# A change to a kernel

A Trainium2 kernel in raw Bass. Each change is traced through the code before it is run; then its result is given, and at the end why.

## The inputs

From the reference program:

~~~python
kernel_name = 'mk_conv_attn_hybrid_d2_conv_nchw256_r4_12e807'
~~~

The reference program's inputs, by name, type and shape:

~~~text
x: float32 [4, 64, 16, 16]
L0_conv_w1: float32 [16, 64]
L0_conv_gamma: float32 [16]
L0_conv_beta: float32 [16]
L0_conv_mean: float32 [16]
L0_conv_var: float32 [16]
L0_conv_w2: float32 [196, 16]
L0_conv_b2: float32 [196]
L0_conv_wp: float32 [64, 64]
L1_attn_Wq: float32 [64, 512]
L1_attn_Wk: float32 [64, 512]
L1_attn_Wv: float32 [64, 512]
L1_attn_Wo: float32 [512, 64]
L1_ffn_Wr: float32 [64, 8]
L1_ffn_br: float32 [8]
L1_ffn_W1: float32 [8, 64, 128]
L1_ffn_b1: float32 [8, 128]
L1_ffn_W2: float32 [8, 128, 64]
L1_ffn_b2: float32 [8, 64]
L1_ffn_gamma: float32 [64]
L1_ffn_beta: float32 [64]
~~~

## The kernel

This version passes the check below. Parts that the changes do not touch are left out, as marked.

~~~python
from contextlib import ExitStack
import concourse.bass as bass
from concourse import mybir
F32 = mybir.dt.float32
BF16 = mybir.dt.bfloat16
U32 = mybir.dt.uint32
ALU = mybir.AluOpType
ACT = mybir.ActivationFunctionType
AX = mybir.AxisListType
P = 128
B, C, H, W = 4, 64, 16, 16
HW = H * W
BH = B // 2
TOK = P
NS = HW // TOK
NT = BH * NS * 2
NQ = BH * NS
K = 7
PAD = K // 2
GC = 16
G = C // GC
CR = C // 4
QUAD = 32
GPAIR = QUAD // GC
HP = H // 2
# ... lines 26 to 35 left out
HEADS = 8
EXP = 8
FF = 128
TOPK = 2
CAPACITY = -(-B * HW * 5 // (4 * EXP))
EPS = 1e-5
BANK = 512
NBANK = 8
F_BN, F_MASK, F_W1, F_PICK = 0, 4, 6, 6 + 2 * CR
F_GROUP = F_PICK + 4 * CR
F_END = F_GROUP + P
C_ID, C_BLK, C_MEAN = 0, P, 2 * P
C_ROW = C_MEAN + 1
# ... lines 49 to 77 stand in the diff
    with ExitStack() as ctx:
        def sb(name, shape, dt=F32):
            return ctx.enter_context(nc.sbuf_tensor(name, shape, dt))
        def sem(name):
            return ctx.enter_context(nc.semaphore(name))
        consts = sb("consts", [P, C_END])
        ident = consts[:, C_ID:C_ID + P]
        blk = consts[:, C_BLK:C_BLK + P]
        front = sb("front", [P, F_END])
        bnv = front[:, F_BN:F_BN + 4]
        mask = front[:, F_MASK:F_MASK + 2]
# ... lines 89 to 94 stand in the diff
        offs_of = consts[0:B, C_OFFS:C_OFFS + B * TOPK]
        blk_row = consts[0:C, C_ROW:C_ROW + C]
        ones = sb("ones", [P, P])
        eps = sb("eps", [P, 1])
        zeros = sb("zeros", [P, BANK], BF16)
        bn_t = sb("bn_t", [P, 7])
        w2r = sb("w2r", [P, G * K * K])
        w2a = sb("w2a", [P, G * K * K], BF16)
        w2d = sb("w2d", [P, G * K * K])
# ... lines 104 to 109 stand in the diff
        wo = sb("wo", [P, HH, C])
        wr = sb("wr", [P, EXP])
        br = sb("br", [1, EXP])
# ... lines 113 to 124 left out
        taps = sb("taps", [P, G, 1 + len(EDGES), TAPS], BF16)
        yf = sb("yf", [P, WB, 2, BH * HP])
        yr = sb("yr", [P, 2, WB, 2, BH * HP])
# ... lines 128 to 135 stand in the diff
        gq = sb("gq", [P, BH, HEADS, C])
        ac = sb("ac", [P, HEADS, BH, C])
        asq = sb("asq", [P, HEADS, BH, C])
        gm = sb("gm", [P, BH, HEADS, 2])
        rsq = sb("rsq", [C, HEADS, BH, 2])
# ... lines 141 to 143 left out
        wqs = sb("wqs", [P, HEADS])
        wqm = sb("wqm", [P, HEADS])
        wqc = sb("wqc", [P, HEADS * C])
# ... lines 147 to 152 left out
        t2 = sb("t2", [P, NT, C])
        t2T = sb("t2T", [P, BH, HW])
        f = sb("f", [P, NT, C])
        fT = sb("fT", [P, BH, HW])
# ... lines 157 to 172 left out
        h = sb("h", [P, B, TOPK, HW])
        fb = sb("fb", [P, NT, C])
        u = sb("u", [P, NT, C])
        n = sb("n", [P, NT, C])
        res = sb("res", [P, BH, HW])
# ... lines 178 to 184 stand in the diff
        read_o = sem("psum_sums_read_by_scalar")
        v_seq = sem("vector_steps")
        dma = {k: sem("loaded_" + k) for k in ("const", "x", "xg", "front", "w2", "wp", "wq", "wk", "wv", "wo", "wr", "w_ffn", "fb1", "fb2", "gb", "br")}
        stored = sem("stored")
        const = {k: sem("made_" + k) for k in ("wk", "wks", "taps", "gram", "m", "xp", "ones", "eps", "zeros", "bias_rows")}
# ... lines 190 to 196 stand in the diff
            "bn_scale_shift", "reduction_parts", "w2_first", "w2_rest", "w2_second", "group_scales", "score_sums")}
        block = ctx.enter_context(nc.Block())
        def wait_chunk(eng, name):
            eng.wait_ge(written, INDEX[name] + 1)
        def wait_read(eng, name):
            j = INDEX[name]
            eng.wait_ge({"V": read_v, "A": read_a, "O": read_o}[CHUNKS[j][1]], reads_until(j))
        def involution_reads(eng, copy, names, read):
            for name in names:
                wait_chunk(eng, name)
                src = bank(name)
                i = int(name[1:])
                if name[0] == "x":
                    t_, q = divmod(4 * i, HP)
                    copy(xw[:, t_, q:q + 4, :], src).then_inc(read, 1)
                else:
# ... lines 213 to 227 stand in the diff
                skip_runtime_bounds_check_because="pick keeps the low three bits only, so it is below EXP")[1]
        def first_layer(eng, b, copied, bias):
            t_, l = divmod(b, 2)
            r = slice(l * C, (l + 1) * C)
            mine = choice(eng, b)
            for k in range(TOPK):
                eng.tensor_copy(w1s[r, t_, k, :].unsqueeze(1), fw1[r, bass.ds(mine[k], 1), :]).then_inc(copied, 1)
            if l:
                eng.wait_ge(copied, TOPK * (t_ + 1))
            for k in range(TOPK):
                eng.tensor_copy(b1s[:, b, k:k + 1], fb1T[:, bass.ds(mine[k], 1)]).then_inc(bias, 1)
            return mine
        def second_layer(eng, b, mine, scaled):
            for k in range(TOPK):
                eng.tensor_scalar(w2s[:, b, k, :].unsqueeze(1), fw2[:, bass.ds(mine[k], 1), :], gate[:, b, k:k + 1], None, ALU.mult).then_inc(scaled, 1)
# ... lines 243 to 251 left out
        def _(sp):
# ... lines 253 to 275 left out
        def _(pool):
# ... lines 277 to 287 left out
            pool.wait_ge(made["tap_parts"], 1)
            pool.wait_ge(const["taps"], 2)
# ... lines 290 to 294 left out
            pool.tensor_scalar(wkm[:, :, :], wks[:, :, :], 1.0 / C, None, ALU.mult).then_inc(made["wkm"], 1)
            pool.wait_ge(made["wkm"], 1)
            for l in range(2):
# ... lines 298 to 308 stand in the diff
            chosen = {}
            for i, b in enumerate((1, 3)):
                chosen[b] = first_layer(pool, b, made["w1s_g"], made["b1s_g"])
                pool.wait_ge(made["b1s_g"], TOPK * (i + 1))
            for i, b in enumerate((1, 3)):
                for k in range(TOPK):
                    pool.tensor_copy(w2c_g[:, i, k, :].unsqueeze(1), fw2[:, bass.ds(chosen[b][k], 1), :]).then_inc(made["w2c_g"], 1)
            wait_read(pool, "gates")
            pool.wait_ge(made["w2c_g"], 2 * TOPK)
            for i, b in enumerate((1, 3)):
                pool.tensor_tensor(w2s[:, b, :, :], w2c_g[:, i, :, :], gate[:, b, :].unsqueeze(2).to_broadcast([P, TOPK, C]), ALU.mult).then_inc(made["w2s_g"], 1)
            pool.wait_ge(dma["fb2"], 16)
            pool.wait_ge(made["f"], NQ)
            pool.wait_ge(made["f_g"], NQ)
            for i in range(BH):
                b = 2 * i + 1
                for k in range(TOPK):
                    pool.tensor_copy(b2t[:, k, :].unsqueeze(1), fb2[:, bass.ds(chosen[b][k], 1), :]).then_inc(made["bias_parts"], 1)
# ... lines 327 to 329 left out
                pool.tensor_tensor(b2s[:, b, :], b2t[:, 0, :], b2t[:, 1, :], ALU.add).then_inc(made["b2s_g"], 1)
                pool.wait_ge(made["b2s_g"], i + 1)
                pool.wait_ge(made["b2s"], i + 1)
                pool.tensor_tensor(fb[:, 4 * i:4 * i + 4, :].rearrange("p (s l) c -> p s (l c)", s=NS), f[:, 4 * i:4 * i + 4, :].rearrange("p (s l) c -> p s (l c)", s=NS),
                                   b2s[:, 2 * i:2 * i + 2, :].rearrange("p l c -> p (l c)").unsqueeze(1).to_broadcast([P, NS, P]), ALU.add).then_inc(made["residual_bias"], 1)
        @block.scalar
        def _(act):
            act.dma_start(xg[:, :], d["x"].rearrange("b (g r) h w -> (b g) (r h w)", r=2)).then_inc(dma["xg"], 16)
            act.dma_start(consts[:, :], d["consts"]).then_inc(dma["const"], 16)
            act.preload_act_table(ACT.Sqrt)
            def copy(dst, src):
                return act.activation(dst, src, ACT.Copy)
            def root(k, i):
                _, mv, sd, _ = norms[k]
                act.wait_ge(made[k + "_var"], i + 1)
                act.activation(sd[:, 2 * i:2 * i + 2], mv[:, 2 * i:2 * i + 2, 1], ACT.Sqrt, bias=eps[:, :]).then_inc(made[k + "_std"], 1)
            def apply(k, dst, src, i):
                _, _, sd, nb = norms[k]
# ... lines 348 to 356 stand in the diff
            act.wait_ge(const["eps"], 1)
            act.wait_ge(dma["front"], 16)
            act.activation(bn_t[:, 0:1], bnv[:, 3:4], ACT.Sqrt, bias=eps[:, :]).then_inc(made["bn_std"], 1)
            act.wait_ge(made["channel_moments"], 1)
            act.activation(gd[:, 0:1], gmv[:, 1:2], ACT.Sqrt, bias=eps[:, :]).then_inc(made["group_deviations"], 1)
            act.wait_ge(dma["w2"], 16)
            copy(w2a[:, :], w2r[:, :]).then_inc(made["w2_first"], 1)
            act.wait_ge(made["w2_rest"], 1)
            copy(w2b[:, :], w2d[:, :]).then_inc(made["w2_second"], 1)
            act.wait_ge(made["bn_scale_shift"], 1)
            wait_chunk(act, "y")
            act.activation(yf[:, :, :, :], bank("y").rearrange("p (o v) -> p o v", v=P)[:, 0, :].rearrange("p (q r w) -> p w r q", r=2, w=WB), ACT.Relu,
                           bias=bn_t[:, 5:6], scale=bn_t[:, 6:7]).then_inc(read_a, 1)
            act.wait_ge(made["tap_parts"], 1)
# ... lines 371 to 408 stand in the diff
            root("f", 1)
            root("f", 2)
            apply("f", f, t2, 0)
            root("f", 3)
            apply("f", f, t2, 1)
# ... lines 414 to 418 left out
            act.activation(t2T[:, :, :], bank("t2T"), ACT.Identity, bias=gb[:, 1:2]).then_inc(read_a, 1)
            wait_read(act, "logits")
            act.activation(rt[:, 0, :], bank("logits")[0:B, 0:EXP], ACT.Exp, bias=rs[:, 0:1], accum_out=rs[:, 1:2]).then_inc(made["exp_first"], 1)
            wait_chunk(act, "fT")
            copy(fT[:, :, :], bank("fT")).then_inc(read_a, 1)
            act.wait_ge(made["scaled_first_softmax"], 1)
            act.activation(rt[:, 2, :], rt[:, 1, :], ACT.Exp, accum_out=rs[:, 3:4]).then_inc(made["exp_second"], 1)
# ... lines 426 to 445 left out
        def _(dve):
# ... lines 447 to 466 left out
            def stats(k, src, i):
                for j in (2 * i, 2 * i + 1):
                    ins = dve.bn_stats(norms[k][0][:, j, :], src[:, j, :])
                mark(ins)
                counted[k, i] = steps[0]
            def moments(k, i):
                st, mv, _, _ = norms[k]
                dve.wait_ge(v_seq, counted[k, i])
                dve.bn_aggr(mv[:, 2 * i, :], st[:, 2 * i, :])
                dve.bn_aggr(mv[:, 2 * i + 1, :], st[:, 2 * i + 1, :]).then_inc(made[k + "_var"], 1)
            def invert(k, i):
                sd = norms[k][2][:, 2 * i:2 * i + 2]
                dve.wait_ge(made[k + "_std"], i + 1)
                dve.reciprocal(sd, sd).then_inc(made[k + "_rs"], 1)
            def shift(k, i):
                _, mv, sd, nb = norms[k]
                j = 2 * i + 1
                dve.wait_ge(made[k + "_var"], i + 1)
                dve.wait_ge(made[k + "_rs"], i + 1)
                dve.scalar_tensor_tensor(nb[:, i:i + 1], mv[:, j, 0:1], -1.0, sd[:, j:j + 1], ALU.mult, ALU.mult).then_inc(made[k + "_nb"], 1)
            def apply(k, dst, src, i, tiles=1):
                _, mv, sd, _ = norms[k]
                dve.wait_ge(made[k + "_var"], i + 1)
                dve.wait_ge(made[k + "_rs"], i + 1)
                for j in range(2 * i, 2 * i + tiles):
                    ins = dve.tensor_scalar(dst[:, j, :], src[:, j, :], mv[:, j, 0:1], sd[:, j:j + 1], ALU.subtract, ALU.mult)
                ins.then_inc(made[k], 1)
# ... lines 494 to 523 left out
            for i in range(BH):
                wait_chunk(dve, f"gn{i}")
                dve.tensor_scalar(xp[:, i, PAD:PAD + H, :], x[:, i, :].rearrange("p (h w) -> p h w", h=H),
                                  bank(f"gn{i}")[:, 0:1], bank(f"gn{i}")[:, 1:2], ALU.subtract, ALU.mult).then_inc(read_v, 1)
# ... lines 528 to 533 left out
            dve.wait_ge(const["taps"], 2)
            dve.scalar_tensor_tensor(w2c[:, :, :, :].rearrange("p g i j -> p (g i j)"), w2b[:, :], mask[:, 1:2], w2d[:, :], ALU.mult, ALU.add).then_inc(made["tap_parts"], 1)
            dve.wait_ge(made["tap_parts"], 1)
            at = TAP0 - PAD
            dve.tensor_copy(taps[:, :, 0, at:at + K * W].rearrange("p g (i j) -> p g i j", j=W)[:, :, :, 0:K], w2c[:, :, :, :]).then_inc(made["taps"], 1)
            flat_y, flat_r = yf[:, :, :, :].rearrange("p w r q -> p (w r q)"), yr[:, :, :, :, :].rearrange("p k w r q -> p k (w r q)")
            wait_read(dve, "y")
            dve.tensor_tensor(flat_r[:, 0, :], flat_y, high_half(flat_y), ALU.subtract).then_inc(made["reduction_parts"], 1)
            dve.wait_ge(made["reduction_parts"], 1)
            dve.tensor_tensor(flat_r[:, 1, :], flat_r[:, 0, :], high_half(flat_r[:, 0, :]), ALU.subtract).then_inc(made["reduction_parts"], 1)
# ... lines 544 to 575 stand in the diff
            dve.tensor_copy(gram[0:C, :, 0:C], gr_ps[0:C, :, 0:C]).then_inc(read_v, 1)
            wait_chunk(dve, "gq0")
            dve.tensor_copy(gq[:, :, 0:HH, :], bank("gq0").rearrange("p (t h e) -> p t h e", t=BH, h=HH)).then_inc(read_v, 1)
            wait_chunk(dve, "gm")
            dve.tensor_copy(gm[:, :, :, :], bank("gm")[:, 0:BH * HEADS * 2].rearrange("p (t h l) -> p t h l", t=BH, l=2)).then_inc(read_v, 1)
            for i in range(2):
                dve.wait_ge(made["scores_squared"], i + 1)
                dve.reduce_sum(ast[:, HH * i:HH * (i + 1), :], asq[:, HH * i:HH * (i + 1), :, :], AX.X).then_inc(made["score_sums"], 1)
            wait_read(dve, "avar")
            dve.reciprocal(ar[:, :, :], asd[:, :, :]).then_inc(made["score_deviations_inverted"], 1)
            dve.wait_ge(made["score_deviations_inverted"], 1)
            for i in range(2):
                dve.tensor_tensor(ac[:, HH * i:HH * (i + 1), :, :], bank(f"attn{i}").rearrange("p (h t e) -> p h t e", h=HH, t=BH),
# ... lines 589 to 595 stand in the diff
                dve.tensor_tensor(pv[:, i, :, :, :, :].rearrange("p l k t c -> p l (k t) c"), src[:, :, :, 0:C],
# ... lines 597 to 603 stand in the diff
                    wait_read(dve, f"o{i}")
                    stats("f", t2, i)
                elif step is apply:
                    apply("f", f, t2, i)
# ... lines 608 to 610 left out
            dve.tensor_tensor(fsm[:, :].rearrange("p (t l) -> p t l", l=2), bank("fsum")[:, 0:BH].unsqueeze(2).to_broadcast([P, BH, 2]),
                              half_of.rearrange("p (t l) -> p t l", l=2), ALU.mult).then_inc(read_v, 1)
            wait_chunk(dve, "logits")
            dve.tensor_reduce(rs[:, 0:1], bank("logits")[0:B, 0:EXP], AX.X, ALU.max, negate=True).then_inc(read_v, 1)
            dve.wait_ge(made["exp_first"], 1)
            dve.reciprocal(rs[:, 2:3], rs[:, 1:2]).then_inc(made["row_sum_inverted"], 1)
            wait_chunk(dve, "loads")
            dve.tensor_scalar(rsc[:, :], bank("loads")[0:B, 0:EXP], float(HW) / CAPACITY, 1.0, ALU.mult, ALU.max).then_inc(read_v, 1)
# ... lines 619 to 646 left out
            def result(i):
# ... lines 648 to 650 left out
                dve.scalar_tensor_tensor(res[:, i, :], bank(f"nT{i}")[:, 0:HW], gb[:, 0:1], t2T[:, i, :], ALU.mult, ALU.add).then_inc(made["result"], 1)
            for step, i in (add_output, 0), (stats, 0), (add_output, 1), (moments, 0), (stats, 1), (add_output, 2), (moments, 1), (invert, 0), (stats, 2), \
# ... lines 653 to 659 left out
                elif step is apply:
                    apply("n", n, u, i)
                else:
                    step("n", i)
            for i in range(BH):
                result(i)
# ... lines 666 to 674 stand in the diff
            def keep_warm(name, n):
                dst = begin(name)
                for _ in range(n):
                    mm(dst, zeros[:, 0:P], zeros[:, :])
            pe.wait_ge(const["zeros"], 1)
# ... lines 680 to 684 left out
            pe.wait_ge(made["group_deviations"], 1)
# ... lines 686 to 688 left out
            for t_ in range(BH):
                mm(begin(f"gn{t_}")[:, 0:2], group[t_ * C:(t_ + 1) * C, :], gs[t_ * C:(t_ + 1) * C, :]).then_inc(written, 1)
# ... lines 691 to 728 left out
            for half in range(2):
                wait_read(pe, f"ys{2 * half + 1}")
                dsts = [begin(f"w{G * half + g}") for g in range(G)]
                for g in range(G):
                    for w in range(8 * half, 8 * half + 8):
                        v = EDGES.index(w) + 1 if w in EDGES else 0
                        for r in range(2):
                            at = TAP0 - W * r - w
                            c0 = ((w - 8 * half) * 2 + r) * 2 * BH * HP
                            ins = mm(dsts[g][:, c0:c0 + 2 * BH * HP], taps[:, g, v, at:at + P], yc[:, w, r, :, :])
# ... lines 739 to 745 stand in the diff
                t_, s = divmod(i, NS)
# ... lines 747 to 782 stand in the diff
            for i in range(2):
                dst = begin(f"gq{i}")
                for t_ in range(BH):
                    ins = mm(dst[:, t_ * HH * C:(t_ + 1) * HH * C], gram[:, t_, :], wq[:, i * HH * C:(i + 1) * HH * C])
                ins.then_inc(written, 1)
# ... lines 788 to 792 left out
            ins.then_inc(written, 1)
            pe.wait_ge(made["wkc"], 2)
            for i in range(2):
                wait_read(pe, f"gq{i}")
                dst = begin(f"attn{i}")
                for q in range(HH):
# ... lines 799 to 826 stand in the diff
                dsts = [begin(f"v{i}{l}") for l in range(2)]
                for q in range(HH):
                    hd = i * HH + q
                    o = slice(hd % 2 * C, hd % 2 * C + C)
                    for t_ in range(BH):
                        c0 = (q // 2 * BH + t_) * VC
                        for l in range(2):
                            r = slice(l * C, (l + 1) * C)
                            ins = mm(dsts[l][o, c0:c0 + VC], prob[r, hd, t_, :], wvT[r, hd, :])
# ... lines 836 to 858 stand in the diff
                wait_read(pe, f"o{i}")
# ... lines 860 to 866 stand in the diff
                pe.wait_ge(made["f"], i + 1)
                pe.wait_ge(made["f_g"], i + 1)
                ins = mm(fsum_[:, t_:t_ + 1], f[:, 2 * i:2 * i + 2, :], meanw, s == 0, s == NS - 1)
                if i == NQ - 1:
                    ins.then_inc(written, 1)
                last = pe.transpose(fT_[:, i * P:(i + 1) * P], f[:, 2 * i:2 * i + 2, :], ident)
# ... lines 873 to 879 stand in the diff
            mm(dst, ones[0:1, 0:B], br[:, :], True, False)
            pe.wait_ge(dma["wr"], 32)
            wait_read(pe, "fsum")
            mm(dst, fsm[:, :], wr[:, :], False, True).then_inc(written, 1)
            dst = begin("loads")[0:B, 0:EXP]
            keep_warm("h0", WARM["logits"])
            pe.wait_ge(made["row_sum_inverted"], 1)
            wait_read(pe, "logits")
            mm(dst, rs[:, 2:3].to_broadcast([B, B]), rt[:, 0, :]).then_inc(written, 1)
# ... lines 889 to 895 left out
            wait_read(pe, "fT")
# ... lines 897 to 904 left out
            for i in range(NQ):
# ... lines 906 to 914 left out
                ins.then_inc(written, 1)
            keep_warm("nT0", WARM["norm3"])
            for i in range(BH):
# ... lines 918 to 923 left out
                ins.then_inc(written, 1)
NAMES = ["x", "L1_attn_Wq", "L1_attn_Wk", "L1_ffn_Wr", "L1_ffn_br", "L1_ffn_W1",
         "L1_ffn_W2", "L1_ffn_b2", "L1_ffn_gamma", "L1_ffn_beta"]
def shape_constants(np):
    c = np.zeros((P, C_END), np.float32)
    p = np.arange(P)
# ... lines 930 to 935 stand in the diff
        c[b, C_OFFS + TOPK * b:C_OFFS + TOPK * (b + 1)] = 0.5
    c[0:C, C_ROW:C_ROW + C] = 1.0 / C
    return c
def front_layout(np, w1, gamma, beta, mean, var, w2, b2, wp):
    f = np.zeros((P, F_END), np.float32)
# ... lines 941 to 960 left out
    wpg = np.zeros((2, GPAIR, GC * 2, GPAIR, 2, C), np.float32)
    for l in range(2):
        for half in range(2):
# ... lines 964 to 985 left out
~~~

## The check

Each version is built for the chip and then run in the instruction-level simulator with its race detector on. The run must end, and the outputs must be finite and agree with the reference within bounds. A version can fail by a data race, a semaphore race, a deadlock, NaN or inf, wrong values, a read of memory that it has not written, or a refusal by the build. The simulator fills memory that was never written with NaN and refuses most reads of bytes that still belong to an earlier tile.

## Change 1, to the kernel above

~~~diff
--- before.py
+++ after.py
@@ -49,29 +49,39 @@
 C_HALF = C_ROW + C
 C_SIGN = C_HALF + B
 C_OFFS = C_SIGN + B * TOPK
-C_END = C_OFFS + B * TOPK
+C_OWN = C_OFFS + B * TOPK
+C_CEN = C_OWN + 2 * GPAIR
+C_END = C_CEN + P
 HH = HEADS // 2
 VC = C + 1
-WARM = {"start": 7, "stats": 2, "bands": 1, "norm1": 3, "gram": 1, "scores": 1,
-        "deviations": 4, "softmax": 1, "values": 1, "m": 2, "output": 2, "norm2": 1,
+WARM = {"start": 7, "stats": 2, "bands": 1, "norm1": 1, "gram": 1, "scores": 1,
+        "deviations": 2, "softmax": 1, "values": 1, "m": 2, "output": 2, "norm2": 1,
         "logits": 2, "loads": 3, "scaled": 2, "two_best": 2, "choice": 4, "norm3": 5}
 CHUNKS = [
     ("gn0", "V"), ("gn1", "V"), ("y", "A"), ("x0", "A"), ("x1", "A"), ("x2", "A"), ("ys0", "V"), ("ys1", "V"), ("ys2", "V"), ("ys3", "V"), ("x3", "A"),
     ("w0", "V"), ("w1", "V"), ("w2", "A"), ("w3", "A"), ("w4", "V"), ("w5", "A"), ("w6", "V"), ("w7", "A"),
-    ("t0", "O"), ("t1", "O"), ("t2", "O"), ("t3", "O"), ("d0", "V"), ("d1", "V"), ("d2", "V"), ("d3", "V"),
-    ("gram", "V"), ("eT", "A"), ("gq0", "V"), ("gq1", "A"), ("gm", "V"), ("attn0", "V"), ("attn1", "V"), ("rows", "A"), ("avar", "A"),
-    ("o0", "O"), ("o1", "O"), ("v00", "V"), ("v01", "V"), ("v10", "V"), ("v11", "V"), ("m", "V"), ("o2", "O"), ("o3", "O"),
+    ("t0", "O"), ("t1", "O"), ("t2", "O"), ("t3", "O"), ("d0", "A"), ("d1", "V"), ("d2", "A"), ("d3", "V"),
+    ("gram", "V"), ("gq0", "V"), ("gq1", "A"), ("gm", "V"), ("attn0", "V"), ("attn1", "V"), ("avar", "A"), ("eT", "A"),
+    ("o0", "O"), ("o1", "O"), ("o2", "O"), ("v00", "V"), ("v01", "V"), ("v10", "V"), ("v11", "V"), ("o3", "O"), ("m", "V"),
     ("t2T", "A"), ("fsum", "V"), ("fT", "A"), ("logits", "V"), ("loads", "V"),
     ("h0", "A"), ("h1", "A"), ("gates", "V"), ("h2", "A"), ("h3", "A"), ("h4", "A"), ("h5", "A"),
     ("h6", "A"), ("h7", "A"), ("ffn0", "V"), ("ffn1", "V"), ("ffn2", "V"), ("ffn3", "V"), ("nT0", "V"), ("nT1", "V"),
 ]
 INDEX = {name: j for j, (name, _) in enumerate(CHUNKS)}
+SHARED = {"m": "v00"}
+def homes():
+    home, earlier, last, ring = {}, {}, {}, 0
+    for name, _ in CHUNKS:
+        if name in SHARED:
+            home[name] = home[SHARED[name]]
+        else:
+            home[name] = ring
+            ring = (ring + 1) % NBANK
+        earlier[name] = last.get(home[name])
+        last[home[name]] = name
+    return home, earlier
+HOME, EARLIER = homes()
 FIRST = [(t, k, l) for t in range(BH) for k in range(TOPK) for l in range(2)]
-E_ACT = [("product", 0), ("product", 1), ("read", 0), ("root", 0), ("product", 2), ("read", 1), ("apply", 0), ("root", 1),
-         ("product", 3), ("read", 2), ("apply", 1), ("root", 2), ("read", 3), ("apply", 2), ("root", 3), ("apply", 3)]
-E_DVE = [("product", 0), ("product", 1), ("stats", 0), ("moments", 0), ("product", 2), ("invert", 0), ("shift", 0), ("stats", 1),
-         ("apply", 0), ("moments", 1), ("product", 3), ("invert", 1), ("shift", 1), ("stats", 2), ("apply", 1), ("moments", 2),
-         ("invert", 2), ("shift", 2), ("stats", 3), ("apply", 2), ("moments", 3), ("invert", 3), ("shift", 3), ("apply", 3)]
 def reads_until(j):
     return sum(1 for _, r in CHUNKS[:j + 1] if r == CHUNKS[j][1])
 def build(nc, d, out):
@@ -89,6 +99,8 @@
         w1d = front[:, F_W1:F_W1 + 2 * CR]
         ypick = front[:, F_PICK:F_PICK + 4 * CR].bitcast(BF16).rearrange("p (l r) -> p l r", l=2)
         group = front[:, F_GROUP:F_GROUP + P]
+        own = consts[:, C_OWN:C_OWN + 2 * GPAIR]
+        cen = consts[:, C_CEN:C_CEN + P]
         meanw = consts[:, C_MEAN:C_MEAN + 1]
         half_of = consts[:, C_HALF:C_HALF + B]
         sign_of = consts[0:B, C_SIGN:C_SIGN + B * TOPK]
@@ -104,6 +116,9 @@
         w2b = sb("w2b", [P, G * K * K], BF16)
         w2c = sb("w2c", [P, G, K, K], BF16)
         wpg = sb("wpg", [P, GPAIR, 2, C])
+        wpx = sb("wpx", [P, GPAIR, 2, C])
+        wpm = sb("wpm", [P, 1])
+        wpc = sb("wpc", [P, GPAIR, 2, C])
         wq = sb("wq", [P, HEADS * C])
         wk = sb("wk", [P, HEADS, 2, C])
         wvT = sb("wvT", [P, HEADS, VC])
@@ -128,8 +143,13 @@
         yc = sb("yc", [P, W, 2, 2, BH * HP], BF16)
         xw = sb("xw", [P, BH, HP, P])
         wt = sb("wt", [P, 2, BH, HP, 2, G, W])
-        dsb = sb("dsb", [P, GPAIR, BH, H, W])
+        dsb = sb("dsb", [P, NQ, GPAIR, P])
         t = sb("t", [P, NT, C])
+        tq = sb("tq", [P, NT, C])
+        ss = sb("ss", [P, NT])
+        ev = sb("ev", [P, NT])
+        evr = sb("evr", [P, NT])
+        ts = sb("ts", [P, NT, C])
         e = sb("e", [P, NT, C])
         eT = sb("eT", [P, BH, HW])
         gram = sb("gram", [P, BH, P])
@@ -178,7 +198,7 @@
         norms = {k: (sb(k + "_st", [P, NT, 6]), sb(k + "_mv", [P, NT, 2]), sb(k + "_sd", [P, NT]), sb(k + "_nb", [P, NQ])) for k in "efn"}
         ps = ctx.enter_context(nc.psum_tensor("ps", [P, NBANK, BANK], F32))
         def bank(name):
-            return ps[:, INDEX[name] % NBANK, :]
+            return ps[:, HOME[name], :]
         written = sem("psum_written")
         read_v = sem("psum_read_by_vector")
         read_a = sem("psum_read_by_scalar")
@@ -190,7 +210,8 @@
         made = {k: sem("done_" + k) for k in (
             "taps", "e", "wqs", "wks", "wqm", "wkm", "wqc", "wkc", "prob", "f", "gate", "w1s", "w1s_g", "w2s", "w2s_g", "b1s", "b1s_g", "b2s", "b2s_g", "bias_parts", "w2c_g", "n", "bn_std", "e_g", "e_nb", "attn_in", "f_g", "n_g",
             "e_rs", "f_rs", "n_rs", "f_nb", "n_nb", "attn_out", "e_var", "e_std", "f_var", "f_std", "n_var", "n_std", "result",
-            "tap_parts", "score_deviations_inverted", "row_sums_inverted", "residual_bias", "values_weighted", "group_variances", "group_deviations", "products_read_by_scalar",
+            "tap_parts", "score_deviations_inverted", "row_sums_inverted", "residual_bias", "values_weighted", "group_variances", "group_deviations", "projection_means", "projection_centred", "squares_summed", "input_stats", "centred_inputs", "input_variances", "input_roots", "e_inverse",
+            "scaled_by_scalar", "scaled_by_vector", "scaled_by_pool", "row_parts", "row_parts_squared",
             "gram_read_by_scalar", "scores_squared", "score_deviations", "m_read_by_scalar",
             "exp_first", "row_sum_inverted", "scaled_first_softmax", "two_best", "exp_second", "gate_difference", "gate_tanh",
             "gate_rows", "choice", "channel_moments",
@@ -213,15 +234,10 @@
                     g, w0 = i % G, 8 * (i // G)
                     copy(wt[:, :, :, :, :, g, w0:w0 + 8].rearrange("p l t q r w -> p (l t q) r w"),
                          src.rearrange("p (w r q) -> p q r w", w=8, r=2)).then_inc(read, 1)
-        def read_product(eng, copy, i, quads, done):
-            t_, s = divmod(i, NS)
+        def read_product(eng, copy, i, read):
             wait_chunk(eng, f"d{i}")
-            for q in quads:
-                r = slice(q * QUAD, (q + 1) * QUAD)
-                g = q * GPAIR % G
-                ins = copy(dsb[r, :, t_, 8 * s:8 * s + 8, :].rearrange("p g h w -> p h g w"),
-                           bank(f"d{i}")[r, :].rearrange("p (h g w) -> p h g w", h=8, g=G)[:, :, g:g + GPAIR, :])
-            ins.then_inc(done, 1)
+            copy(dsb[:, i, :, :].rearrange("p g (h w) -> p g h w", h=8),
+                 bank(f"d{i}")[:, 0:2 * P].rearrange("p (h g w) -> p g h w", h=8, g=GPAIR)).then_inc(read, 1)
         def choice(eng, b):
             return nc.values_load_multi_w_load_instructions(
                 pick[b:b + 1, :], engines=[eng.engine], min_val=0, max_val=EXP - 1,
@@ -298,11 +314,21 @@
                 half = slice(l * C, (l + 1) * C)
                 pool.tensor_tensor(wk[half, :, l, :], wk[half, :, l, :], wkm[half, :, l].unsqueeze(2).to_broadcast([C, HEADS, C]), ALU.subtract).then_inc(made["wkc"], 1)
             pool.wait_ge(made["wkc"], 2)
+            for i in range(NQ - 1):
+                j = 2 * i + 1
+                pool.wait_ge(made["centred_inputs"], i + 1)
+                pool.wait_ge(made["e_inverse"], i + 1)
+                pool.tensor_scalar(ts[:, j, :], t[:, j, :], evr[:, j:j + 1], None, ALU.mult).then_inc(made["scaled_by_pool"], 1)
             pool.wait_ge(made["wqs"], 1)
             pool.tensor_scalar(wqm[:, :], wqs[:, :], 1.0 / C, None, ALU.mult).then_inc(made["wqm"], 1)
             pool.wait_ge(made["wqm"], 1)
             pool.tensor_tensor(wqc[:, :].rearrange("p (h d) -> p h d", h=HEADS), wq[:, :].rearrange("p (h d) -> p h d", h=HEADS),
                                wqm[:, :].unsqueeze(2).to_broadcast([P, HEADS, C]), ALU.subtract).then_inc(made["wqc"], 1)
+            pool.wait_ge(made["scaled_by_pool"], NQ - 1)
+            pool.wait_ge(made["scaled_by_scalar"], 3)
+            pool.wait_ge(made["scaled_by_vector"], 2)
+            pool.wait_ge(made["input_roots"], 1)
+            pool.tensor_tensor(e[:, :, :], ts[:, :, :], norms["e"][2][:, :].unsqueeze(2).to_broadcast([P, NT, C]), ALU.mult).then_inc(made["e"], 1)
             pool.wait_ge(dma["w_ffn"], 48)
             pool.wait_ge(dma["fb1"], 16)
             pool.wait_ge(made["choice"], 1)
@@ -348,9 +374,19 @@
                 j = 2 * i + 1
                 act.wait_ge(made[k + "_nb"], i + 1)
                 act.activation(dst[:, j, :], src[:, j, :], ACT.Identity, scale=sd[:, j:j + 1], bias=nb[:, i:i + 1]).then_inc(made[k + "_g"], 1)
-            def read_input(i):
+            def center_input(i):
+                act.wait_ge(made["squares_summed" if i % 2 == 0 else "input_stats"], i // 2 + 1)
+                ins = copy(t[:, 2 * i:2 * i + 2, :], bank(f"t{i}")[:, 0:P])
+                ins.then_inc(made["centred_inputs"], 1)
+                return ins
+            def sum_squares(i):
                 act.wait_ge(made["attn_in"], i + 1)
-                copy(t[:, 2 * i:2 * i + 2, :], bank(f"t{i}")[:, 0:P]).then_inc(read_o, 1)
+                for j in (2 * i, 2 * i + 1):
+                    ins = act.activation(tq[:, j, :], bank(f"t{i}")[:, (j - 2 * i) * C:(j - 2 * i + 1) * C], ACT.Square, accum_out=ss[:, j:j + 1])
+                ins.then_inc(made["squares_summed"], 1)
+            def scale_input(i, j):
+                act.wait_ge(made["e_inverse"], i + 1)
+                act.activation(ts[:, j, :], t[:, j, :], ACT.Copy, scale=evr[:, j:j + 1]).then_inc(made["scaled_by_scalar"], 1)
             def read_output(i):
                 act.wait_ge(made["attn_out"], i + 1)
                 copy(t2[:, 2 * i:2 * i + 2, :], bank(f"o{i}")[:, 0:P]).then_inc(read_o, 1)
@@ -371,38 +407,48 @@
             act.wait_ge(const["taps"], 2)
             for v in (3, 4, 6):
                 edge_taps(copy, v, made["taps"])
-            involution_reads(act, copy, [c for c, r in CHUNKS[INDEX["x0"]:INDEX["w7"] + 1] if r == "A"], read_a)
-            for step, i in E_ACT:
-                if step == "product":
-                    read_product(act, copy, i, (2, 3), made["products_read_by_scalar"])
-                elif step == "read":
-                    read_input(i)
-                elif step == "root":
-                    root("e", i)
-                else:
-                    apply("e", e, t, i)
+            involution_reads(act, copy, [c for c, r in CHUNKS[INDEX["x0"]:INDEX["x3"] + 1] if r == "A"], read_a)
+            act.wait_ge(dma["wp"], 16)
+            act.activation(wpx[:, :, :, :], wpg[:, :, :, :], ACT.Copy, scale=-1.0 / C, accum_out=wpm[:, 0:1]).then_inc(made["projection_means"], 1)
+            involution_reads(act, copy, [c for c, r in CHUNKS[INDEX["w0"]:INDEX["w7"] + 1] if r == "A"], read_a)
+            read_product(act, copy, 0, read_a)
+            sum_squares(0)
+            read_product(act, copy, 2, read_a)
+            center_input(0)
+            act.wait_ge(made["centred_inputs"], 1)
+            scale_input(0, 0)
+            center_input(1)
+            act.wait_ge(made["centred_inputs"], 2)
+            scale_input(1, 2)
+            sum_squares(2)
+            center_input(2)
+            center_input(3)
+            act.wait_ge(made["centred_inputs"], 4)
+            scale_input(3, 7)
+            act.wait_ge(made["input_variances"], NQ)
+            act.activation(norms["e"][2][:, :], ev[:, :], ACT.Sqrt).then_inc(made["input_roots"], 1)
             act.wait_ge(const["gram"], 1)
             wait_chunk(act, "gram")
             copy(gram[C:, :, C:], bank("gram")[C:, 0:BH * P].rearrange("p (t q) -> p t q", t=BH)[:, :, C:]).then_inc(made["gram_read_by_scalar"], 1)
-            wait_chunk(act, "eT")
-            copy(eT[:, :, :], bank("eT")).then_inc(read_a, 1)
             wait_chunk(act, "gq1")
             copy(gq[:, :, HH:, :], bank("gq1").rearrange("p (t h e) -> p t h e", t=BH, h=HH)).then_inc(read_a, 1)
             for i in range(2):
                 wait_chunk(act, f"attn{i}")
                 act.activation(asq[:, HH * i:HH * (i + 1), :, :], bank(f"attn{i}"), ACT.Square).then_inc(made["scores_squared"], 1)
-            wait_chunk(act, "rows")
-            act.activation(rsq[:, :, :, :], bank("rows")[0:C, 0:HEADS * BH * 2], ACT.Square).then_inc(read_a, 1)
+            act.wait_ge(made["row_parts"], 1)
+            act.activation(rsq[:, :, :, :], bank("avar")[0:C, 2 * HEADS * BH:4 * HEADS * BH], ACT.Square).then_inc(made["row_parts_squared"], 1)
             wait_chunk(act, "avar")
             act.activation(asd[:, :, :], bank("avar")[:, 0:HEADS * BH], ACT.Sqrt, bias=eps[:, :]).then_inc(read_a, 1)
             act.preload_act_table(ACT.Exp)
             for i in range(2):
                 wait_read(act, f"attn{i}")
                 act.activation(prob[:, HH * i:HH * (i + 1), :, :], ac[:, HH * i:HH * (i + 1), :, :], ACT.Exp).then_inc(made["prob"], 1)
+            wait_chunk(act, "eT")
+            copy(eT[:, :, :], bank("eT")).then_inc(read_a, 1)
             act.preload_act_table(ACT.Sqrt)
             act.wait_ge(const["m"], 1)
             wait_chunk(act, "m")
-            copy(m[C:, :, 1, :], bank("m")[C:, 0:BH * C].rearrange("p (t j) -> p t j", t=BH)).then_inc(made["m_read_by_scalar"], 1)
+            copy(m[C:, :, 1, :], bank("m")[C:, BANK - BH * C:].rearrange("p (t j) -> p t j", t=BH)).then_inc(made["m_read_by_scalar"], 1)
             for i in range(NQ):
                 read_output(i)
             root("f", 0)
@@ -544,32 +590,64 @@
             dve.wait_ge(const["bias_rows"], 1)
             for half in range(2):
                 wait_chunk(dve, f"ys{2 * half + 1}")
-                two = INDEX[f"ys{2 * half}"] % NBANK
+                two = HOME[f"ys{2 * half}"]
                 dve.tensor_copy(yc[0:BIAS0, 8 * half:8 * half + 8, :, :, :].rearrange("p (j w) r l q -> p j (w r l q)", j=2),
                                 ps[0:BIAS0, two:two + 2, 0:HW]).then_inc(read_v, 2)
             mine = [c for c, r in CHUNKS[INDEX["x3"]:INDEX["w7"] + 1] if r == "V"]
             involution_reads(dve, dve.tensor_copy, mine, read_v)
-            dve.wait_ge(dma["wq"], 32)
+            dve.wait_ge(made["projection_means"], 1)
+            dve.wait_ge(dma["const"], 16)
+            dve.wait_ge(dma["wp"], 16)
+            dve.scalar_tensor_tensor(wpc[:, :, :, :].rearrange("p g l c -> p (g l) c"), own.unsqueeze(2).to_broadcast([P, 2 * GPAIR, C]), wpm[:, 0:1],
+                                     wpg[:, :, :, :].rearrange("p g l c -> p (g l) c"), ALU.mult, ALU.add).then_inc(made["projection_centred"], 1)
             dve.wait_ge(dma["wk"], 32)
-            dve.reduce_sum(wqs[:, :], wq[:, :].rearrange("p (h e) -> p h e", h=HEADS), AX.X).then_inc(made["wqs"], 1)
             dve.wait_ge(const["wks"], 1)
             for l in range(2):
                 r = slice(l * C, (l + 1) * C)
                 dve.reduce_sum(wks[r, :, l], wk[r, :, l, :], AX.X).then_inc(made["wks"], 1)
-            for step, i in E_DVE:
-                if step == "product":
-                    read_product(dve, dve.tensor_copy, i, (0, 1), read_v)
-                elif step == "stats":
-                    wait_read(dve, f"t{i}")
-                    stats("e", t, i)
-                elif step == "moments":
-                    moments("e", i)
-                elif step == "invert":
-                    invert("e", i)
-                elif step == "shift":
-                    shift("e", i)
+            dve.wait_ge(dma["wq"], 32)
+            dve.reduce_sum(wqs[:, :], wq[:, :].rearrange("p (h e) -> p h e", h=HEADS), AX.X).then_inc(made["wqs"], 1)
+            def input_stats(i):
+                dve.wait_ge(made["attn_in"], i + 1)
+                for j in (2 * i, 2 * i + 1):
+                    ins = dve.bn_stats(norms["e"][0][:, j, :], bank(f"t{i}")[:, (j - 2 * i) * C:(j - 2 * i + 1) * C])
+                ins.then_inc(made["input_stats"], 1)
+            def input_moments(i):
+                st, mv, _, _ = norms["e"]
+                dve.wait_ge(made["input_stats"], i // 2 + 1)
+                dve.bn_aggr(mv[:, 2 * i, :], st[:, 2 * i, :])
+                dve.bn_aggr(mv[:, 2 * i + 1, :], st[:, 2 * i + 1, :]).then_inc(made["e_var"], 1)
+            def input_variance(i):
+                if i % 2 == 0:
+                    dve.wait_ge(made["squares_summed"], i // 2 + 1)
+                    ins = dve.tensor_scalar(ev[:, 2 * i:2 * i + 2], ss[:, 2 * i:2 * i + 2], 1.0 / C, EPS, ALU.mult, ALU.add)
                 else:
-                    apply("e", e, t, i)
+                    dve.wait_ge(made["e_var"], i // 2 + 1)
+                    ins = dve.tensor_scalar(ev[:, 2 * i:2 * i + 2], norms["e"][1][:, 2 * i:2 * i + 2, 1], EPS, None, ALU.add)
+                ins.then_inc(made["input_variances"], 1)
+            def input_inverse(i):
+                dve.wait_ge(made["input_variances"], i + 1)
+                dve.reciprocal(evr[:, 2 * i:2 * i + 2], ev[:, 2 * i:2 * i + 2]).then_inc(made["e_inverse"], 1)
+            def input_scale(i, j):
+                dve.wait_ge(made["centred_inputs"], i + 1)
+                dve.wait_ge(made["e_inverse"], i + 1)
+                dve.tensor_scalar(ts[:, j, :], t[:, j, :], evr[:, j:j + 1], None, ALU.mult).then_inc(made["scaled_by_vector"], 1)
+            read_product(dve, dve.tensor_copy, 1, read_v)
+            input_variance(0)
+            input_inverse(0)
+            input_stats(1)
+            input_moments(1)
+            read_product(dve, dve.tensor_copy, 3, read_v)
+            input_variance(1)
+            input_inverse(1)
+            input_variance(2)
+            input_inverse(2)
+            input_stats(3)
+            input_moments(3)
+            input_scale(2, 4)
+            input_variance(3)
+            input_inverse(3)
+            input_scale(3, 6)
             dve.wait_ge(const["gram"], 1)
             wait_chunk(dve, "gram")
             gr_ps = bank("gram")[:, 0:BH * P].rearrange("p (t q) -> p t q", t=BH)
@@ -589,7 +667,7 @@
                                   ar[:, HH * i:HH * (i + 1), :].unsqueeze(3).to_broadcast([P, HH, BH, C]), ALU.mult).then_inc(read_v, 1)
             for i in range(2):
                 wait_chunk(dve, f"v{i}1")
-                two = INDEX[f"v{i}0"] % NBANK
+                two = HOME[f"v{i}0"]
                 src = ps[:, two:two + 2, 0:HH * VC].rearrange("p l (k c) -> p l k c", c=VC)
                 dve.reciprocal(rsum[:, i, :, :], src[:, :, :, C]).then_inc(made["row_sums_inverted"], 1)
                 dve.wait_ge(made["row_sums_inverted"], i + 1)
@@ -597,7 +675,7 @@
                                   rsum[:, i, :, :].unsqueeze(3).to_broadcast([P, 2, HH, C]), ALU.mult).then_inc(read_v, 2)
             dve.wait_ge(const["m"], 1)
             wait_chunk(dve, "m")
-            dve.tensor_copy(m[0:C, :, 0, :], bank("m")[0:C, 0:BH * C].rearrange("p (t j) -> p t j", t=BH)).then_inc(read_v, 1)
+            dve.tensor_copy(m[0:C, :, 0, :], bank("m")[0:C, BANK - BH * C:].rearrange("p (t j) -> p t j", t=BH)).then_inc(read_v, 1)
             for step, i in (stats, 0), (stats, 1), (moments, 0), (stats, 2), (moments, 1), (stats, 3), (invert, 0), (moments, 2), (shift, 0), \
                     (invert, 1), (moments, 3), (apply, 0), (shift, 1), (invert, 2), (apply, 1), (shift, 2), (invert, 3), (apply, 2), (shift, 3), (apply, 3):
                 if step is stats:
@@ -666,9 +744,8 @@
         @block.tensor
         def _(pe):
             def begin(name):
-                j = INDEX[name]
-                if j >= NBANK:
-                    wait_read(pe, CHUNKS[j - NBANK][0])
+                if EARLIER[name]:
+                    wait_read(pe, EARLIER[name])
                 return bank(name)
             def mm(dst, lhsT, rhs, start=True, stop=True):
                 return pe.matmul(dst, lhsT, rhs, start=start, stop=stop)
@@ -739,7 +816,7 @@
                     ins.then_inc(written, 1)
             for i in range(NQ):
                 t_, s = divmod(i, NS)
-                mm(begin(f"t{i}")[:, 0:P], x[:, t_, s * TOK:(s + 1) * TOK], ident, True, False).then_inc(written, 1)
+                mm(begin(f"t{i}")[:, 0:P], x[:, t_, s * TOK:(s + 1) * TOK], cen, True, False).then_inc(written, 1)
             wait_read(pe, "w6")
             wait_read(pe, "w7")
             def group_product(i):
@@ -747,36 +824,47 @@
                 dst = begin(f"d{i}")
                 for j in range(4):
                     q = 4 * s + j
-                    for l in range(2):
-                        ins = mm(dst[l * C:(l + 1) * C, j * P:(j + 1) * P], xw[:, t_, q, l * C:(l + 1) * C], wt[:, l, t_, q, :, :, :])
+                    for quad in range(P // QUAD):
+                        l, g = divmod(quad * GPAIR, G)
+                        r = slice(quad * QUAD, (quad + 1) * QUAD)
+                        ins = mm(dst[r, j * C:(j + 1) * C], xw[:, t_, q, r], wt[:, l, t_, q, :, g:g + GPAIR, :])
                 ins.then_inc(written, 1)
             def project(i):
+                wait_read(pe, f"d{i}")
+                for g in range(GPAIR):
+                    ins = mm(bank(f"t{i}")[:, 0:P], dsb[:, i, g, :], wpc[:, g, :, :], False, g == GPAIR - 1)
+                ins.then_inc(made["attn_in"], 1)
+            def residual(i):
                 t_, s = divmod(i, NS)
-                wait_read(pe, f"d{i}")
-                pe.wait_ge(made["products_read_by_scalar"], i + 1)
+                dst = begin(f"o{i}")[:, 0:P]
+                mm(dst, x[:, t_, s * TOK:(s + 1) * TOK], ident, True, False)
                 for g in range(GPAIR):
-                    ins = mm(bank(f"t{i}")[:, 0:P], dsb[:, g, t_, 8 * s:8 * s + 8, :], wpg[:, g, :, :], False, g == GPAIR - 1)
-                ins.then_inc(made["attn_in"], 1)
+                    ins = mm(dst, dsb[:, i, g, :], wpg[:, g, :, :], False, False)
+                ins.then_inc(written, 1)
             group_product(0)
-            pe.wait_ge(dma["wp"], 16)
-            for i in range(1, NQ):
+            group_product(1)
+            pe.wait_ge(made["projection_centred"], 1)
+            for i in range(2, NQ):
+                project(i - 2)
                 group_product(i)
-                project(i - 1)
-            project(NQ - 1)
-            gram_, eT_ = begin("gram"), begin("eT")
-            for i in range(NQ):
+            project(2)
+            def gram_part(i, dst):
                 t_, s = divmod(i, NS)
-                pe.wait_ge(made["e"], i + 1)
-                pe.wait_ge(made["e_g"], i + 1)
-                last = mm(gram_[:, t_ * P:(t_ + 1) * P], e[:, 2 * i:2 * i + 2, :], e[:, 2 * i:2 * i + 2, :], s == 0, s == NS - 1)
-                if i == NQ - 1:
-                    last.then_inc(written, 1)
-                ins = pe.transpose(eT_[:, i * P:(i + 1) * P], e[:, 2 * i:2 * i + 2, :], ident)
-                if i == NQ - 1:
-                    ins.then_inc(written, 1)
-                if 0 < i < NQ - 1:
-                    keep_warm("gq0", WARM["norm1"])
-            keep_warm("gq0", WARM["gram"])
+                pe.wait_ge(made["centred_inputs"], i + 1)
+                pe.wait_ge(made["scaled_by_scalar"], (1, 2, 2, 3)[i])
+                pe.wait_ge(made["scaled_by_pool"], (1, 2, 3, 3)[i])
+                pe.wait_ge(made["scaled_by_vector"], (0, 0, 1, 2)[i]) if i >= 2 else None
+                return mm(dst[:, t_ * P:(t_ + 1) * P], t[:, 2 * i:2 * i + 2, :], ts[:, 2 * i:2 * i + 2, :], s == 0, s == NS - 1)
+            project(3)
+            pe.wait_ge(made["scaled_by_scalar"], 1)
+            dst = begin("gram")
+            gram_part(0, dst)
+            keep_warm("attn0", WARM["norm1"])
+            gram_part(1, dst)
+            keep_warm("attn0", WARM["norm1"])
+            gram_part(2, dst)
+            gram_part(3, dst).then_inc(written, 1)
+            keep_warm("attn0", WARM["gram"])
             pe.wait_ge(dma["wq"], 32)
             wait_read(pe, "gram")
             pe.wait_ge(made["gram_read_by_scalar"], 1)
@@ -799,28 +887,31 @@
                     hd = i * HH + q
                     ins = mm(dst[:, q * P:(q + 1) * P], wk[:, hd, :, :], gq[:, :, hd, :])
                 ins.then_inc(written, 1)
-            dst = begin("rows")
+            dst = begin("avar")
             pe.wait_ge(made["wqc"], 1)
             wait_read(pe, "gm")
             for hd in range(HEADS):
-                ins = mm(dst[0:C, hd * 4:hd * 4 + 4], wqc[:, hd * C:(hd + 1) * C], gm[:, :, hd, :])
-            ins.then_inc(written, 1)
-            for i in range(2):
-                pe.wait_ge(made["scores_squared"], i + 1)
-                keep_warm("avar", WARM["scores"])
-            dst = begin("avar")
-            wait_read(pe, "rows")
+                c0 = 2 * HEADS * BH + hd * 4
+                ins = mm(dst[0:C, c0:c0 + 4], wqc[:, hd * C:(hd + 1) * C], gm[:, :, hd, :])
+            ins.then_inc(made["row_parts"], 1)
+            pe.wait_ge(made["scores_squared"], 1)
+            keep_warm("eT", WARM["scores"])
+            residual(0)
+            pe.wait_ge(made["row_parts_squared"], 1)
             for l in range(2):
                 mm(dst[l * C:(l + 1) * C, 0:HEADS * BH], blk_row, rsq[:, :, :, l], True, False)
             pe.wait_ge(made["score_sums"], 2)
             mm(dst[:, 0:HEADS * BH], blk, ast[:, :, :], False, True).then_inc(written, 1)
-            wait_read(pe, "t3")
+            residual(1)
+            dst = begin("eT")
+            pe.wait_ge(made["e"], 1)
+            for i in range(NQ):
+                ins = pe.transpose(dst[:, i * P:(i + 1) * P], e[:, 2 * i:2 * i + 2, :], ident)
+            ins.then_inc(written, 1)
             wait_read(pe, "avar")
-            mm(begin("o0")[:, 0:P], ident, t[:, 0:2, :], True, False).then_inc(written, 1)
-            keep_warm("o1", WARM["deviations"])
+            keep_warm("o2", WARM["deviations"])
             wait_read(pe, "attn0")
-            mm(begin("o1")[:, 0:P], ident, t[:, 2:4, :], True, False).then_inc(written, 1)
-            keep_warm("v00", WARM["softmax"])
+            keep_warm("o2", WARM["softmax"])
             pe.wait_ge(dma["wv"], 16)
             for i in range(2):
                 pe.wait_ge(made["prob"], i + 1)
@@ -836,23 +927,22 @@
                             if q == HH - 1 and t_ == BH - 1:
                                 ins.then_inc(written, 1)
             pe.wait_ge(dma["wo"], 16)
-            dst = begin("m")
             for i in range(HH):
                 if i % 2 == 0:
-                    keep_warm("fT", WARM["values"])
+                    residual(2 + i // 2)
+                    if i == 0:
+                        dst = begin("m")[:, BANK - BH * C:]
                     wait_read(pe, f"v{i // 2}1")
                 for l in range(2):
                     for t_ in range(BH):
                         ins = mm(dst[l * C:(l + 1) * C, t_ * C:(t_ + 1) * C], pv[:, i // 2, l, i % 2, t_, :], wo[:, i, :], i == 0 and t_ == 0, i == HH - 1 and t_ == BH - 1)
             ins.then_inc(written, 1)
-            keep_warm("fT", WARM["m"])
+            keep_warm("h0", WARM["m"])
             wait_read(pe, "eT")
             wait_read(pe, "m")
             pe.wait_ge(made["m_read_by_scalar"], 1)
             for i in range(NQ):
                 t_, s = divmod(i, NS)
-                if i >= 2:
-                    mm(begin(f"o{i}")[:, 0:P], ident, t[:, 2 * i:2 * i + 2, :], True, False).then_inc(written, 1)
                 mm(bank(f"o{i}")[:, 0:P], eT[:, t_, s * TOK:(s + 1) * TOK], m[:, t_, :, :], False, True).then_inc(made["attn_out"], 1)
             dst = begin("t2T")
             for i in range(NQ):
@@ -860,7 +950,7 @@
                 ins = pe.transpose(dst[:, i * P:(i + 1) * P], t2[:, 2 * i:2 * i + 2, :], ident)
                 if i == NQ - 1:
                     ins.then_inc(written, 1)
-                keep_warm("fT", WARM["output"])
+                keep_warm("h0", WARM["output"])
             fT_, fsum_ = begin("fT"), begin("fsum")
             for i in range(NQ):
                 t_, s = divmod(i, NS)
@@ -873,7 +963,7 @@
                 if i == NQ - 1:
                     last.then_inc(written, 1)
                 else:
-                    keep_warm("logits", WARM["norm2"])
+                    keep_warm("h0", WARM["norm2"])
             dst = begin("logits")[0:B, 0:EXP]
             pe.wait_ge(const["ones"], 1)
             pe.wait_ge(dma["br"], 16)
@@ -930,6 +1020,10 @@
     c[:, C_ID:C_ID + P] = np.eye(P)
     c[:, C_BLK:C_BLK + P] = (p[:, None] // C == p[None, :] // C) / (C * C)
     c[:, C_MEAN] = 1.0 / HW
+    for g in range(GPAIR):
+        for l in range(2):
+            c[:, C_OWN + 2 * g + l] = (p // C == l) & (p % QUAD // GC == g)
+    c[:, C_CEN:C_CEN + P] = np.eye(P) - (p[:, None] // C == p[None, :] // C) / C
     c[:, C_HALF:C_HALF + B] = p[:, None] // C == np.arange(B)[None, :] % 2
     for b in range(B):
         c[b, C_SIGN + TOPK * b:C_SIGN + TOPK * (b + 1)] = [0.5, -0.5]
~~~

### Trace

1. Inventory, in diff order.
- WARM counts change. CHUNKS is reordered: d0 and d2 become "A", "rows" goes, avar/eT/o2/m move. `homes()` sets the banks, with m in v00's bank.
- New constants `own` and `cen`; new SBUF wpx, wpm, wpc, tq, ss, ev, evr, ts; dsb is reshaped.
- `bank()` uses HOME. Many new `made` semaphores.
- `read_product` copies the whole d product on one engine.
- Pool adds three scalings and the product e.
- ACT: `read_input` becomes `center_input`, `sum_squares` and `scale_input`; the input section is unrolled; rows are squared out of avar's bank; the eT copy moves.
- DVE: wpc, input stats, variances and inverses; m is read from the last 128 columns.
- PE: `begin` uses EARLIER, x is multiplied by `cen`, d is in quads, plus `residual`, `gram_part` and a new order of avar, eT, o and m.
- Host constants for `own` and `cen`.

2. Banks by hand. Indices 0 to 26 keep index mod 8: t0=3, t1=4, t2=5, t3=6, d0=7, d1=0, d2=1, d3=2. Then gram=3, gq0=4, gq1=5, gm=6, attn0=7, attn1=0, avar=1, eT=2, o0=3, o1=4, o2=5, v00=6, v01=7, v10=0, v11=1, o3=2, m=6 (shared), t2T=3. So EARLIER["gram"]="t0", EARLIER["gq0"]="t1", EARLIER["o3"]="eT", EARLIER["m"]="v00". The DVE's two-bank slices for v00/v01 (6,7) and v10/v11 (0,1) are adjacent.

3. Product stage. `group_product` writes 4 x 64 = 256 columns. Each quad takes 32 columns of xw and writes its own 32 partitions, with l,g = (0,0),(0,2),(1,0),(1,2), which is legal column tiling. The reader takes `[:, 0:2 * P]` as (h=8, g=2, w=16) = 256, which matches. Reads of d0 and d2 increment read_a, and d1 and d3 increment read_v, in CHUNKS order after w7 and w6. `project(i)` waits through `wait_read(pe, f"d{i}")`. These counts agree.

4. Is wpc ready before the first projection? ACT waits on dma["wp"], sums into wpm, and increments projection_means. DVE waits for that and for const, writes wpc, and increments projection_centred; PE waits on it before `project(0)`. ACT splits its involution reads into x0..x3 and w0..w7, the same order as before. The line `pe.wait_ge(made["projection_centred"], 1)` closes this.

5. Input chain, first trip. `project(0)` makes attn_in=1. ACT `sum_squares(0)` makes squares_summed=1. DVE variance 0 and inverse 0 make e_inverse=1. `center_input(0)` waits for squares_summed>=1 and makes centred_inputs=1, and scale (0,0) makes scaled_by_scalar=1.
Middle trip, i=1: DVE reads d1 and PE runs `project(1)`. DVE stats(1) makes input_stats=1, and ACT centres 1. Scale (1,2) needs e_inverse>=2, which needs DVE past d3; PE issues `group_product(3)` after `project(1)` with no wait on ACT's later work.
Last trip: `project(3)`, stats(3) makes input_stats=2, centre 3, e_inverse=4, ACT scales j=7 and DVE j=6. No cycle so far.

6. Scaling coverage: ACT j=0,2,7; Pool j=1,3,5; DVE j=4,6. All eight are covered. The gram_part thresholds are scalar (1,2,2,3), pool (1,2,3,3), and vector 1,2 for i=2,3. They match the issue order on each engine, so ts is fully written before each matmul.

7. Now the release of the t banks. PE reaches `dst = begin("gram")`, that is `wait_read(pe, "t0")`. CHUNKS still has `("t0", "O")`, and `wait_read` maps "O" to read_o. `reads_until(19)` counts O chunks up to t0, giving 1, so PE waits for read_o >= 1. Who increments it? The removed `read_input` ended in `.then_inc(read_o, 1)`. Its replacement has `ins.then_inc(made["centred_inputs"], 1)` and `return ins`. The four calls `center_input(0)` to `center_input(3)` drop the returned instruction, so none adds read_o.

8. The remaining printed increment of read_o is in `read_output`: `copy(t2[...], bank(f"o{i}")...).then_inc(read_o, 1)`. It first waits for `made["attn_out"] >= i + 1`. PE raises attn_out in the eT by m loop, far after gram on its own in-order stream. ACT also waits on `wait_chunk(act, "gram")` (written >= 28) before reaching `read_output(0)`. So PE at begin("gram") waits for ACT, and ACT waits for gram. The cycle holds on every schedule.

9. Could a left-out line increment read_o? The totals of the earlier version speak against it. t0..t3 gave 1..4, and o0..o3 gave 5..8, matching `wait_read(dve, f"o{i}")` at 5..8. The old code had exactly four increments from `read_input` and four from `read_output`. An additional one would have let a wait pass early. With the first four gone, the count tops out at 4, and even the o waits could not be met.

10. Further on, never reached: `written` is incremented out of CHUNKS order. After attn1 it is 33. `residual(0)` makes it 34, which is what `wait_chunk(act, "avar")` asks, while the avar matmuls come later. avar's own increment makes it 35, which meets eT's wait, though eT is written after `residual(1)`. ACT could thus read banks 1 and 2 against PE writes, a data race. It lies behind gram in PE's stream.

11. The same numbering for v and m: v00..v11 bring 38..41, and `residual(2)` 42. The v01 wait at 40 is met after v10, and the v11 wait at 42 after `residual(2)`. m makes 44, equal to its wait. These come late but are safe.

12. Anything failing before gram? ACT's accum_out sums into ss and wpm are each read behind a semaphore. Reads of t1 by DVE and then ACT are ordered by input_stats, and of t0 by ACT's own squares_summed wait. DVE's bn_stats, at one PSUM input each, are legal. Pool touches only SBUF. The `cen` matmul opens each t bank's group with start, and the projections accumulate on its bits. Nothing stops earlier.

13. Weighing: the certain fault met first is the missing read_o increment. PE should stop at begin("gram"), with ACT and DVE waiting for gram. The avar/eT race ranks behind it, since execution does not reach it. The forecast is a deadlock.

Verdict before the run: it deadlocks (chance of passing: 2 in 100).

### Result

The version deadlocked.

~~~text
DeadlockException: Deadlock detected!
simulate(): machine quiescent with 25 timeline(s) still parked — deadlock:
  core 0 I-1141: parked on SemWait { wait: SyncWait { sync_type: semaphore, id: 103, ant_name: Some("psum_sums_read_by_scalar"), wait_mode: sem_ge_imm, wait_value: Some(1), wait_reg: None }, receive_overhead_ns: 12 }
  core 0 I-123: parked on SemWait { wait: SyncWait { sync_type: semaphore, id: 205, ant_name: Some("done_choice"), wait_mode: sem_ge_imm, wait_value: Some(1), wait_reg: None }, receive_overhead_ns: 8 }
  core 0 I-323: parked on SemWait { wait: SyncWait { sync_type: semaphore, id: 100, ant_name: Some("psum_written"), wait_mode: sem_ge_imm, wait_value: Some(28), wait_reg: None }, receive_overhead_ns: 8 }
  core 0 I-537: parked on SemWait { wait: SyncWait { sync_type: semaphore, id: 100, ant_name: Some("psum_written"), wait_mode: sem_ge_imm, wait_value: Some(28), wait_reg: None }, receive_overhead_ns: 7 }
[cut]
~~~

## Trying a fix

Steps 7 to 9 found it: I-1141 is parked on psum_sums_read_by_scalar for 1, the `begin("gram")` wait on t0, and I-323 and I-537 on psum_written for 28, gram's count. `centred_inputs` already follows each t bank's last read, so the t chunks can use it. Step 10's avar and eT miscount is also mended.

~~~diff
--- before.py
+++ after.py
@@ -61,5 +61,5 @@
     ("gn0", "V"), ("gn1", "V"), ("y", "A"), ("x0", "A"), ("x1", "A"), ("x2", "A"), ("ys0", "V"), ("ys1", "V"), ("ys2", "V"), ("ys3", "V"), ("x3", "A"),
     ("w0", "V"), ("w1", "V"), ("w2", "A"), ("w3", "A"), ("w4", "V"), ("w5", "A"), ("w6", "V"), ("w7", "A"),
-    ("t0", "O"), ("t1", "O"), ("t2", "O"), ("t3", "O"), ("d0", "A"), ("d1", "V"), ("d2", "A"), ("d3", "V"),
+    ("t0", "C"), ("t1", "C"), ("t2", "C"), ("t3", "C"), ("d0", "A"), ("d1", "V"), ("d2", "A"), ("d3", "V"),
     ("gram", "V"), ("gq0", "V"), ("gq1", "A"), ("gm", "V"), ("attn0", "V"), ("attn1", "V"), ("avar", "A"), ("eT", "A"),
     ("o0", "O"), ("o1", "O"), ("o2", "O"), ("v00", "V"), ("v01", "V"), ("v10", "V"), ("v11", "V"), ("o3", "O"), ("m", "V"),
@@ -222,5 +222,5 @@
         def wait_read(eng, name):
             j = INDEX[name]
-            eng.wait_ge({"V": read_v, "A": read_a, "O": read_o}[CHUNKS[j][1]], reads_until(j))
+            eng.wait_ge({"V": read_v, "A": read_a, "O": read_o, "C": made["centred_inputs"]}[CHUNKS[j][1]], reads_until(j))
         def involution_reads(eng, copy, names, read):
             for name in names:
@@ -897,5 +897,4 @@
             pe.wait_ge(made["scores_squared"], 1)
             keep_warm("eT", WARM["scores"])
-            residual(0)
             pe.wait_ge(made["row_parts_squared"], 1)
             for l in range(2):
@@ -903,5 +902,4 @@
             pe.wait_ge(made["score_sums"], 2)
             mm(dst[:, 0:HEADS * BH], blk, ast[:, :, :], False, True).then_inc(written, 1)
-            residual(1)
             dst = begin("eT")
             pe.wait_ge(made["e"], 1)
@@ -909,4 +907,6 @@
                 ins = pe.transpose(dst[:, i * P:(i + 1) * P], e[:, 2 * i:2 * i + 2, :], ident)
             ins.then_inc(written, 1)
+            residual(0)
+            residual(1)
             wait_read(pe, "avar")
             keep_warm("o2", WARM["deviations"])
~~~

The t waits become `centred_inputs` 1 to 4, and the O waits for o0 to o3 become 1 to 4, which `read_output` supplies. With both residuals after the transposes, avar brings `written` to 34 and eT to 35, as their readers ask; o0 and o1 give 36 and 37. The v waits stay late but reachable. The risk is a left-out line that names a bank or a count by the old order, or a fault beyond gram. Chance of passing: 83 in 100.

The patched version passed the check.

The run confirms that the t waits on `centred_inputs` release the banks and that nothing later fails; the patched version was not run on a chip. The patch cures the fault, but no run tested the reordering of `residual` alone. It gives up `residual(0)` and `residual(1)` as work ahead of the waits on `row_parts_squared` and `e`. A read_o increment in `center_input` would be another place, if one copy can carry both increments.

## Why change 1 failed

The deciding rule comes from the code: the reads of the chunks must bring the semaphore that `wait_read` selects for a chunk to the count that `reads_until` gives, without needing work that stands behind that wait. Before the change `read_input` did so for the t chunks, with `.then_inc(read_o, 1)` on its copy.

A chip would hang as well: the Trainium skill's page Debugging Trainium Hangs lists unsatisfiable semaphore waits as a cause (not run).

The trace in hindsight. The forecast was right. Steps 7 and 8 decided it, and both hold. Step 9 rested partly on inference about left-out lines; the parked wait at 1 supports it.

Step 10's second fault was not reached, so no run showed it. The patched version does not have it: PE issues avar, eT, `residual(0)`, `residual(1)`, so `written` goes 34, 35, 36, 37 in the order of the chunk list. The late waits of step 11 stay as they were. In the patched version the t chunks are counted apart, and the O counts are 1 to 4 for o0 to o3.

To carry over. When a change moves or replaces a read of a PSUM bank, list every wait that releases the bank through the shared read counter, and check that the new read still increments that counter, or that the wait is moved to one that it does increment. Then check, for every wait on the shared `written` counter, that its count can be reached only after the chunk's own write has incremented it. Keeping the order of the chunk list is one way; the v chunks, which are written before o2, show that an increment earlier than its place in the list makes its own wait late, and such a wait must still be reachable.
